# Expert phase: a small GpSimd instruction with its own tile and semaphore ahead of each accumulating row scatter, and simpler input preparation in the host wrapper

A Trainium2 kernel in raw Bass, reviewed for correctness before it was run.

## The reference

~~~python
import numpy as np
import jax
import jax.numpy as jnp
def _softmax(x, axis=-1):
    return jax.nn.softmax(x, axis=axis)
def _gelu(x):
    return jax.nn.gelu(x, approximate=True)
def _silu(x):
    return jax.nn.silu(x)
def _sigmoid(x):
    return jax.nn.sigmoid(x)
def _layernorm(x, axis=-1, eps=1e-05):
    m = jnp.mean(x, axis=axis, keepdims=True)
    v = jnp.var(x, axis=axis, keepdims=True)
    return (x - m) / jnp.sqrt(v + eps)
def _scatter_add(tgt, idx, src, axis=0):
    return tgt.at[idx].add(src)
def _segment_sum(src, seg, n):
    return jax.ops.segment_sum(src, seg, n)
kernel_name = 'mk_xattn_ffn_d1_seqx_r4_6858bc'
def setup_inputs(seed: int=0):
    np.random.seed(seed)
    _w = jnp.asarray
    def _rec_inputs():
        import jax
        import jax.numpy as jnp
        _rk = jax.random.key(seed)
        x = -0.0002928 + 1 * jax.random.normal(jax.random.fold_in(_rk, 1), (8, 256, 256), jnp.float32)
        _lenS = 256 - jax.random.randint(jax.random.fold_in(_rk, 7), (8,), 0, max(1, 256 // 4) + 1, jnp.int32)
        _lenS2 = 120 - jax.random.randint(jax.random.fold_in(_rk, 8), (8,), 0, max(1, 120 // 4) + 1, jnp.int32)
        _ctx_1024P = jax.random.normal(jax.random.fold_in(_rk, 11), (8, 16, 256), jnp.float32)
        _ctx_1024c = jax.random.dirichlet(jax.random.fold_in(_rk, 511), 0.3 * jnp.ones((16,), jnp.float32), (8, 120))
        _ctx_1024t = jnp.einsum('bsk,bkd->bsd', _ctx_1024c, _ctx_1024P)
        _ctx_1024t = _ctx_1024t * jax.lax.rsqrt(jnp.mean(jnp.square(_ctx_1024t)) + 1e-12) * 0.953939
        ctx_1024 = -1.39393e-06 + 0.999914 * (_ctx_1024t + 0.3 * jax.random.normal(jax.random.fold_in(_rk, 611), (8, 120, 256), jnp.float32))
        _validS = jnp.arange(256)[None, :] < _lenS[:, None]
        _validS2 = jnp.arange(120)[None, :] < _lenS2[:, None]
        _causal = jnp.tril(jnp.ones((256, 256), dtype=bool))
        mask_BxSxS2_bk1 = jnp.broadcast_to(_validS2[:, None, :], (8, 256, 120))
        return (x, ctx_1024, mask_BxSxS2_bk1)
    x, ctx_1024, mask_BxSxS2_bk1 = _rec_inputs()
    def _L0_xattn_setup():
        import jax, jax.numpy as jnp
        import numpy as np
        B, T, C = (2, 512, 256)
        H, DQK, DV = (16, 64, 64)
        def _split_heads(x, d):
            b, t, _ = x.shape
            return x.reshape(b, t, H, d).transpose(0, 2, 1, 3)
        key = jax.random.key(seed)
        ks = jax.random.split(key, 8)
        s = 0.03
        Q = jax.random.normal(ks[0], (B, T, C), jnp.float32)
        K = jax.random.normal(ks[1], (B, T, C), jnp.float32)
        V = jax.random.normal(ks[2], (B, T, C), jnp.float32)
        mask = jnp.broadcast_to(jnp.triu(jnp.ones((T, T), bool), 1), (B, T, T))
        Wq = jax.random.normal(ks[3], (C, H * DQK), jnp.float32) * s
        Wk = jax.random.normal(ks[4], (C, H * DQK), jnp.float32) * s
        Wv = jax.random.normal(ks[5], (C, H * DV), jnp.float32) * s
        Wo = jax.random.normal(ks[6], (H * DV, C), jnp.float32) * s
        bq = jnp.zeros((H * DQK,), jnp.float32)
        bk = jnp.zeros((H * DQK,), jnp.float32)
        bv = jnp.zeros((H * DV,), jnp.float32)
        bo = jnp.zeros((C,), jnp.float32)
        return {'Q': Q, 'K': K, 'V': V, 'mask': mask, 'Wq': Wq, 'bq': bq, 'Wk': Wk, 'bk': bk, 'Wv': Wv, 'bv': bv, 'Wo': Wo, 'bo': bo}
    _L0_xattn_all = _L0_xattn_setup()
    _L0_xattn_in = {k: v for k, v in _L0_xattn_all.items() if k in ('Wq', 'bq', 'Wk', 'bk', 'Wv', 'bv', 'Wo', 'bo')}
    del _L0_xattn_all
    def _L0_ffn_setup():
        import jax, jax.numpy as jnp
        import numpy as np
        B, S, H = (2, 512, 256)
        F = 1024
        E = 8
        TOP_K = 2
        SHARED_SCALE = 0.1
        EPS = 1e-09
        def _moe_forward(x3, Wg, W1, b1, W2, b2, Ws1, bs1, Ws2, bs2):
            b, s, h = x3.shape
            x = x3.reshape(-1, h)
            T = x.shape[0]
            logits = x @ Wg
            probs = jax.nn.softmax(logits, axis=-1)
            vals, idx = jax.lax.top_k(probs, TOP_K)
            weights = vals / (jnp.sum(vals, axis=-1, keepdims=True) + EPS)
            cw = jnp.zeros((T, E), dtype=x.dtype).at[jnp.arange(T)[:, None], idx].set(weights)
            hpre = jnp.einsum('th,ehf->tef', x, W1) + b1
            act = jax.nn.silu(hpre)
            y = jnp.einsum('tef,efh->teh', act, W2) + b2
            out = jnp.einsum('te,teh->th', cw, y)
            shared = jax.nn.silu(x @ Ws1 + bs1) @ Ws2 + bs2
            out = out + SHARED_SCALE * shared
            return out.reshape(b, s, h)
        key = jax.random.key(seed)
        ks = jax.random.split(key, 10)
        sc = 0.02
        return {'hidden_states': jax.random.normal(ks[0], (B, S, H), dtype=jnp.float32), 'Wg': jax.random.normal(ks[1], (H, E), dtype=jnp.float32) * sc, 'W1': jax.random.normal(ks[2], (E, H, F), dtype=jnp.float32) * sc, 'b1': jnp.zeros((E, F), dtype=jnp.float32), 'W2': jax.random.normal(ks[3], (E, F, H), dtype=jnp.float32) * sc, 'b2': jnp.zeros((E, H), dtype=jnp.float32), 'Ws1': jax.random.normal(ks[4], (H, F), dtype=jnp.float32) * sc, 'bs1': jnp.zeros((F,), dtype=jnp.float32), 'Ws2': jax.random.normal(ks[5], (F, H), dtype=jnp.float32) * sc, 'bs2': jnp.zeros((H,), dtype=jnp.float32)}
    _L0_ffn_all = _L0_ffn_setup()
    _L0_ffn_in = {k: v for k, v in _L0_ffn_all.items() if k in ('Wg', 'W1', 'b1', 'W2', 'b2', 'Ws1', 'bs1', 'Ws2', 'bs2')}
    del _L0_ffn_all
    return {'x': x, 'ctx_1024': ctx_1024, 'mask_BxSxS2_bk1': mask_BxSxS2_bk1, 'L0_xattn_Wq': _L0_xattn_in['Wq'], 'L0_xattn_bq': _L0_xattn_in['bq'], 'L0_xattn_Wk': _L0_xattn_in['Wk'], 'L0_xattn_bk': _L0_xattn_in['bk'], 'L0_xattn_Wv': _L0_xattn_in['Wv'], 'L0_xattn_bv': _L0_xattn_in['bv'], 'L0_xattn_Wo': _L0_xattn_in['Wo'], 'L0_xattn_bo': _L0_xattn_in['bo'], 'L0_ffn_Wg': _L0_ffn_in['Wg'], 'L0_ffn_W1': _L0_ffn_in['W1'], 'L0_ffn_b1': _L0_ffn_in['b1'], 'L0_ffn_W2': _L0_ffn_in['W2'], 'L0_ffn_b2': _L0_ffn_in['b2'], 'L0_ffn_Ws1': _L0_ffn_in['Ws1'], 'L0_ffn_bs1': _L0_ffn_in['bs1'], 'L0_ffn_Ws2': _L0_ffn_in['Ws2'], 'L0_ffn_bs2': _L0_ffn_in['bs2']}
def reference(x, ctx_1024, mask_BxSxS2_bk1, L0_xattn_Wq, L0_xattn_bq, L0_xattn_Wk, L0_xattn_bk, L0_xattn_Wv, L0_xattn_bv, L0_xattn_Wo, L0_xattn_bo, L0_ffn_Wg, L0_ffn_W1, L0_ffn_b1, L0_ffn_W2, L0_ffn_b2, L0_ffn_Ws1, L0_ffn_bs1, L0_ffn_Ws2, L0_ffn_bs2):
    import jax
    import jax.numpy as jnp
    def _L0_xattn_ref(Q, K, V, mask, Wq, bq, Wk, bk, Wv, bv, Wo, bo):
        import jax, jax.numpy as jnp
        import numpy as np
        B, T, C = (2, 512, 256)
        H, DQK, DV = (16, 64, 64)
        def _split_heads(x, d):
            b, t, _ = x.shape
            return x.reshape(b, t, H, d).transpose(0, 2, 1, 3)
        q = _split_heads(Q @ Wq + bq, DQK)
        k = _split_heads(K @ Wk + bk, DQK)
        v = _split_heads(V @ Wv + bv, DV)
        scores = jnp.einsum('bhqd,bhkd->bhqk', q, k) / jnp.sqrt(jnp.float32(DQK))
        scores = jnp.where(mask[:, None, :, :], -jnp.inf, scores)
        weights = jax.nn.softmax(scores, axis=-1)
        attn = jnp.einsum('bhqk,bhkd->bhqd', weights, v)
        out = attn.transpose(0, 2, 1, 3).reshape(Q.shape[0], Q.shape[1], H * DV)
        return out @ Wo + bo
    def _L0_ffn_ref(hidden_states, Wg, W1, b1, W2, b2, Ws1, bs1, Ws2, bs2):
        import jax, jax.numpy as jnp
        import numpy as np
        B, S, H = (2, 512, 256)
        F = 1024
        E = 8
        TOP_K = 2
        SHARED_SCALE = 0.1
        EPS = 1e-09
        def _moe_forward(x3, Wg, W1, b1, W2, b2, Ws1, bs1, Ws2, bs2):
            b, s, h = x3.shape
            x = x3.reshape(-1, h)
            T = x.shape[0]
            logits = x @ Wg
            probs = jax.nn.softmax(logits, axis=-1)
            vals, idx = jax.lax.top_k(probs, TOP_K)
            weights = vals / (jnp.sum(vals, axis=-1, keepdims=True) + EPS)
            cw = jnp.zeros((T, E), dtype=x.dtype).at[jnp.arange(T)[:, None], idx].set(weights)
            hpre = jnp.einsum('th,ehf->tef', x, W1) + b1
            act = jax.nn.silu(hpre)
            y = jnp.einsum('tef,efh->teh', act, W2) + b2
            out = jnp.einsum('te,teh->th', cw, y)
            shared = jax.nn.silu(x @ Ws1 + bs1) @ Ws2 + bs2
            out = out + SHARED_SCALE * shared
            return out.reshape(b, s, h)
        return _moe_forward(hidden_states, Wg, W1, b1, W2, b2, Ws1, bs1, Ws2, bs2)
    x = x + _L0_xattn_ref(_layernorm(x, axis=-1), ctx_1024, ctx_1024, mask_BxSxS2_bk1, L0_xattn_Wq, L0_xattn_bq, L0_xattn_Wk, L0_xattn_bk, L0_xattn_Wv, L0_xattn_bv, L0_xattn_Wo, L0_xattn_bo)
    x = x + _L0_ffn_ref(_layernorm(x, axis=-1), L0_ffn_Wg, L0_ffn_W1, L0_ffn_b1, L0_ffn_W2, L0_ffn_b2, L0_ffn_Ws1, L0_ffn_bs1, L0_ffn_Ws2, L0_ffn_bs2)
    return x
_drawn_inputs = setup_inputs
def setup_inputs(seed=0):
    import zlib
    import numpy as np
    out = dict(_drawn_inputs(seed))
    spreads = {'L0_xattn_bq': (0.0, 0.61),
     'L0_xattn_bk': (0.0, 0.8),
     'L0_xattn_bv': (0.0, 0.1),
     'L0_xattn_bo': (0.0, 0.1),
     'L0_ffn_b1': (0.0, 0.334),
     'L0_ffn_b2': (0.0, 0.1),
     'L0_ffn_bs1': (0.0, 0.8),
     'L0_ffn_bs2': (0.0, 0.8)}
    factors = {'L0_ffn_Ws1': 5.721, 'L0_ffn_Ws2': 5.41}
    for name, (base, spread) in spreads.items():
        noise = np.random.default_rng([zlib.crc32(name.encode()), seed]).standard_normal(out[name].shape)
        drawn = base * np.exp(spread * noise) if base else spread * noise
        out[name] = jnp.asarray(drawn.astype(out[name].dtype))
    for name, factor in factors.items():
        out[name] = (out[name] * factor).astype(out[name].dtype)
    return out
~~~

## The kernel before

This version passed the check below.

Parts that the change does not touch are left out, as marked.

~~~python
import concourse.bass as bass
from concourse import mybir
from contextlib import ExitStack
F32 = mybir.dt.float32
F32R = mybir.dt.float32r
BF16 = mybir.dt.bfloat16
I32 = mybir.dt.int32
U32 = mybir.dt.uint32
U8 = mybir.dt.uint8
ALU = mybir.AluOpType
ACT = mybir.ActivationFunctionType
AX = mybir.AxisListType
def xattn_moe_kernel(nc, x, ctx_in, mask, wq, bq, wk, bk, wv, bv, wo, bo,
                     wg, w1, b1, w2, b2, ws1, bs1, ws2, bs2, out):
    B, S, C = x.shape
    SK = ctx_in.shape[1]
    HD = wq.shape[1]
    D = 64
    P = 128
    KC = C // P
    PAIRS = HD // P
    TILES = B * S // P
    GB = 2
    G = B // GB
    GT = TILES // G
    QT = S // P
    GW = GT * P
    SK2 = 2 * SK
    VW = 3 * D
    EPS = 1e-5
    SHARED = 0.1
    NE = wg.shape[1]
    F = w1.shape[2]
    NBLK = 2 * TILES + NE - 1
    NOBODY = B * S
    ROW = C + 9
    MASKED = -1e30
    es = ExitStack()
    with es:
        def sem(name):
            return es.enter_context(nc.semaphore(name))
        def sb(name, shape, dt, stack=es):
            return stack.enter_context(nc.sbuf_tensor(name, shape, dt))
# ... lines 44 to 52 left out
        slots = nc.dram_tensor("slots", (NBLK * P, ROW), F32, kind="Internal").ap()
# ... lines 54 to 92 left out
        def pb(name):
            return ps.enter_context(nc.psum_tensor(name, [P, 512], F32))
# ... lines 95 to 98 left out
        names = """pad padded ve x2_kept bias_in mask_in ctx_in w_hi w_lo const zeros ln1 xbo xcopied xt ct
                   xt_hi xt_lo ct_hi ct_lo vp v_hi_s v_lo_s mb qk_q qk_k q_hi_s k_hi_s q_lo_s k_lo_s
                   sc mx sub ex sm rc nrm tp p_hi p_lo pv a_hi a_lo wo_d x2 ln2 dv_st dv_ag dv_rs""".split()
        s = {n: sem(n) for n in names}
        x_in = [sem(f"x_in{g}") for g in range(G)]
        wraw_in = [sem(f"wraw_in{i}") for i in range(4)]
        x_v = x.rearrange("b (t p) c -> p (b t) c", p=P)
        m_v = mask.rearrange("b (t p) k -> p (b t) k", p=P)
        w_views = [wv.rearrange("(k p) n -> p k n", p=P), wk.rearrange("(k p) n -> p k n", p=P),
                   wq.rearrange("(k p) n -> p k n", p=P), wo.rearrange("(k p) n -> p k n", p=P)]
        ctx_v = ctx_in.rearrange("b k c -> k b c")
        def w_of(i, lo, view=None):
            return (wt_lo if lo else wt_hi)[:, i, :].rearrange("p (k n) -> p k n", n=(w_views[i] if view is None else view).shape[2])
        def three(pe, o, st, mo, first, last):
            nc.tensor.matmul(o, st(0), mo(0), start=first, stop=False)
            nc.tensor.matmul(o, st(0), mo(1), start=False, stop=False)
            return nc.tensor.matmul(o, st(1), mo(0), start=False, stop=last)
        with nc.Block() as block:
            @block.sync
            def _(sp):
# ... lines 119 to 141 left out
                sp.wait_ge(s["padded"], 16)
            @block.gpsimd
            def _(pool):
                def rsqrt(stat):
                    pool.wait_ge(s["dv_ag"], stat * GT + GT)
                    nc.gpsimd.tensor_tensor(vareps[:, :], mv[:, :, 1], epst[:, :], ALU.add).then_inc(s["ve"], 1)
                    pool.wait_ge(s["ve"], stat + 1)
                    nc.gpsimd.tensor_tensor(rstd[:, :], vareps[:, :], mhalf[:, :], ALU.pow).then_inc(s["dv_rs"], 1)
                nc.gpsimd.memset(mhalf[:, :], -0.5).then_inc(s["zeros"], 1)
                nc.gpsimd.memset(epst[:, :], EPS).then_inc(s["zeros"], 1)
                nc.gpsimd.memset(ident[:, :], 0.0).then_inc(s["zeros"], 1)
                nc.gpsimd.memset(identb[:, :], 0.0).then_inc(s["zeros"], 1)
                pool.wait_ge(s["zeros"], 4)
                for m in (ident, identb):
                    nc.gpsimd.affine_select(out=m[:, :], in_=m[:, :], compare_op=ALU.not_equal, fill=1.0, base=0,
                                            pattern=[[-1, P]], channel_multiplier=1).then_inc(s["const"], 1)
                for z in (k_hi, k_lo, v_hi, v_lo):
                    nc.gpsimd.memset(z[:].bitcast(F32), 0.0).then_inc(s["const"], 1)
                for g in range(G):
                    rsqrt(g)
                for i in range(4):
                    pool.wait_ge(s["w_hi"], i + 1)
                    nc.gpsimd.tensor_tensor(wt_lo[:, i, :], stage[:, i % 2, :], wt_hi[:, i, :].bitcast(F32),
                                            ALU.subtract).then_inc(s["w_lo"], 1)
                    if i == 0:
                        pool.wait_ge(s["bias_in"], 64)
                pool.wait_ge(s["w_lo"], 4)
                nc.gpsimd.memset(padrow[:, :], 0.0).then_inc(s["pad"], 1)
                pool.wait_ge(s["pad"], 1)
                nc.gpsimd.memset(padrow[:, C:C + 1].bitcast(I32), NOBODY).then_inc(s["pad"], 1)
                for t in range(G):
                    pool.wait_ge(s["ln1"], t + 1)
                    nc.gpsimd.tensor_tensor(xall[:, t * GT:(t + 1) * GT, :], xall[:, t * GT:(t + 1) * GT, :],
                                            bo_bc[:, :].rearrange("p (a c) -> p a c", a=1).broadcast_to([P, GT, C]),
                                            ALU.add).then_inc(s["xbo"], 1)
                with pool.Fori(0, G) as g:
                    pool.wait_ge(s["xt"], g * KC)
                    nc.gpsimd.tensor_copy(xhat[:, :, :], xrows[:, bass.ds(g * GT, GT), 0:C]).then_inc(s["xcopied"], 1)
                    for p in range(PAIRS):
                        for b in range(GB):
                            pool.wait_ge(s["rc"], (g * PAIRS + p) * GB + b + 1)
                            pt = pr[:, p % 2, b * QT:(b + 1) * QT, :, :]
                            nc.gpsimd.tensor_tensor(
                                pt, pt, rsum[:, p % 2, b * QT:(b + 1) * QT, :].rearrange("p t (h a) -> p t h a", a=1)
                                .broadcast_to([P, QT, 2, SK]), ALU.mult).then_inc(s["nrm"], 1)
                    pool.wait_ge(s["x2"], g * 2 + 2)
                    nc.gpsimd.tensor_copy(xall[:, bass.ds(g * GT, GT), :], x2g).then_inc(s["x2_kept"], 1)
                    rsqrt(g + G)
            @block.scalar
# ... lines 191 to 249 left out
            def _(dve):
# ... lines 251 to 267 left out
                with dve.Fori(0, G) as g:
# ... lines 269 to 289 left out
                    def qk_lo(p):
                        dve.wait_ge(s["q_hi_s"], g * PAIRS + p + 1)
                        nc.vector.scalar_tensor_tensor(out=q_lo[:, :], in0=bank_q[:, :], scalar=bqk[:, 0, p:p + 1],
                                                       in1=q_hi[:, :].bitcast(F32), op0=ALU.add, op1=ALU.subtract).then_inc(s["q_lo_s"], 1)
                        dve.wait_ge(s["k_hi_s"], 2 * (g * PAIRS + p + 1))
                        for e in range(2):
                            r = slice(e * D, (e + 1) * D)
                            nc.vector.scalar_tensor_tensor(
                                out=k_lo[r, :, e * SK:(e + 1) * SK],
                                in0=bank_k[r, 0:GB * SK].rearrange("p (b k) -> p b k", b=GB), scalar=bqk[r, 1, p:p + 1],
                                in1=k_hi[r, :, e * SK:(e + 1) * SK].bitcast(F32), op0=ALU.add, op1=ALU.subtract).then_inc(s["k_lo_s"], 1)
                    def max_sub(p):
                        n = g * PAIRS + p
# ... lines 303 to 314 left out
                    def sums(p):
                        n = g * PAIRS + p
                        for b in range(GB):
                            dve.wait_ge(s["ex"], n * GB + b + 1)
                            nc.vector.tensor_reduce(ssum[:, p % 2, b * QT:(b + 1) * QT, :],
                                                    pr[:, p % 2, b * QT:(b + 1) * QT, :, :], AX.X, ALU.add).then_inc(s["sm"], 1)
                            dve.wait_ge(s["sm"], n * GB + b + 1)
                            nc.vector.reciprocal(rsum[:, p % 2, b * QT:(b + 1) * QT, :],
# ... lines 323 to 329 left out
                    def a_lo(p):
                        dve.wait_ge(s["a_hi"], g * PAIRS + p + 1)
                        nc.vector.scalar_tensor_tensor(out=aT_lo[:, p, :], in0=bank_o[:, :], scalar=bqk[:, 2, p:p + 1],
                                                       in1=aT_hi[:, p, :].bitcast(F32), op0=ALU.add, op1=ALU.subtract).then_inc(s["a_lo"], 1)
                    qk_lo(0)
                    for p in range(PAIRS):
# ... lines 336 to 345 left out
                    for h in range(2):
# ... lines 347 to 352 left out
                        nc.vector.tensor_tensor(x2g[:, 2 * h:2 * h + 2, :],
                                                (bank_m, bank_k)[h][:, :].rearrange("p (t c) -> p t c", t=2), xa,
                                                ALU.add).then_inc(s["x2"], 1)
                    dve.wait_ge(s["x2"], g * 2 + 2)
                    norm(lambda t: x2g[:, t, :], "ln2", g + G,
# ... lines 358 to 465 left out
        NF = F // P
        TE = TILES * NE
# ... lines 468 to 500 left out
        r.close()
        s.update({n: sem(n) for n in """zt_in ztp z_hi z_lo wgin wsh_hi wsh_lo lgt rexp rdve rpre rios
                  wsin bsin xb2 hp silu h_hi h_lo yp ysum outst scat iot rowsready placed routed""".split()})
        ws_in = [sem(f"ws_in{i}") for i in range(2)]
        ws_views = [ws1.rearrange("(k p) n -> p k n", p=P), ws2.rearrange("(k p) n -> p k n", p=P)]
        at_assign = []
        zbanks = [bank_q, bank_k, bank_m, bank_o]
        with nc.Block() as block:
            @block.sync
            def _(sp):
# ... lines 511 to 516 left out
                sp.wait_ge(s["outst"], 16 * G)
            @block.gpsimd
            def _(pool):
                nc.gpsimd.iota(iotas[:, 0:NE], pattern=[[-1, NE]], base=NE, channel_multiplier=0).then_inc(s["iot"], 1)
                nc.gpsimd.iota(iotas[:, NE:NE + TILES], pattern=[[P, TILES]], base=0, channel_multiplier=1).then_inc(s["iot"], 1)
                nc.gpsimd.iota(iotas[:, NE + TILES:], pattern=[[1, NBLK]], base=0, channel_multiplier=0).then_inc(s["iot"], 1)
                nc.gpsimd.memset(onesb[:, :], 1.0).then_inc(s["iot"], 1)
                nc.gpsimd.memset(ones8[:, :], 1.0).then_inc(s["iot"], 1)
                nc.gpsimd.memset(reset[:, :, :], 1.0).then_inc(s["iot"], 1)
                pool.wait_ge(s["iot"], 6)
                nc.gpsimd.affine_select(out=below[:, :], in_=onesb[:, :], compare_op=ALU.is_gt, fill=0.0, base=0,
                                        pattern=[[1, P]], channel_multiplier=-1).then_inc(s["iot"], 1)
                nc.gpsimd.memset(reset[:, :, 0:1], 0.0).then_inc(s["iot"], 1)
                for i in range(2):
                    pool.wait_ge(s["wsh_hi"], i + 1)
                    nc.gpsimd.tensor_tensor(wt_lo[:, i, :], stage[:, i, :], wt_hi[:, i, :].bitcast(F32),
                                            ALU.subtract).then_inc(s["wsh_lo"], 1)
                pool.wait_ge(s["placed"], 1)
                for t in range(TILES):
                    for c in range(2):
                        nc.gpsimd.indirect_dma_start(
                            out=slots, out_offset=bass.IndirectOffsetOnAxis(ap=place[:, c, t:t + 1].bitcast(U32), axis=0),
                            in_=xrows[:, t, :], in_offset=None).then_inc(s["scat"], 16)
                pool.wait_ge(s["scat"], 2 * TILES * 16)
            @block.scalar
            def _(act):
# ... lines 543 to 567 left out
            def _(dve):
                steps = [0]
                def link(ins):
                    steps[0] += 1
                    ins.then_inc(s["rdve"], 1)
                    dve.wait_ge(s["rdve"], steps[0])
                def over(v, n):
                    return v.rearrange("p (t a) -> p t a", a=1).broadcast_to([P, v.shape[1], n])
                dve.wait_ge(s["wgin"], 17)
                nc.vector.tensor_tensor(wg_lo[:, :, :], wg_raw[:, :, :], wg_hi[:, :, :].bitcast(F32), ALU.subtract).then_inc(s["wgin"], 1)
                for j in range(G * KC):
                    dve.wait_ge(s["z_hi"], j + 1)
                    c = slice((j // KC) * GW, (j // KC + 1) * GW)
                    nc.vector.tensor_tensor(zT_lo[:, j % KC, c], zbanks[j % 4][:, :], zT_hi[:, j % KC, c].bitcast(F32), ALU.subtract).then_inc(s["z_lo"], 1)
                lg = bank_t[0][:, 0:TE].rearrange("p (t e) -> p t e", e=NE)
                dve.wait_ge(s["lgt"], 1)
                link(nc.vector.tensor_reduce(rm["m"][:, :], lg, AX.X, ALU.max))
                link(nc.vector.tensor_tensor(rt["d"][:, :, :], lg, over(rm["m"][:, :], NE), ALU.subtract))
                dve.wait_ge(s["rexp"], 1)
                link(nc.vector.tensor_reduce(rm["sum"][:, :], rt["p"][:, :, :], AX.X, ALU.add))
                link(nc.vector.reciprocal(rm["rs"][:, :], rm["sum"][:, :]))
                link(nc.vector.tensor_tensor(rt["p"][:, :, :], rt["p"][:, :, :], over(rm["rs"][:, :], NE), ALU.mult))
                dve.wait_ge(s["iot"], 8)
                link(nc.vector.tensor_copy(falling[:, :], iotas[:, 0:NE]))
                link(nc.vector.tensor_copy(xrows[:, :, C].bitcast(I32), iotas[:, NE:NE + TILES]))
                link(nc.vector.tensor_copy(blockno[:, :], iotas[:, NE + TILES:]))
                fall = falling[:, :].rearrange("p (a e) -> p a e", a=1).broadcast_to([P, TILES, NE])
                def pick(prob, m, t, oh):
                    link(nc.vector.tensor_reduce(m, prob, AX.X, ALU.max))
                    link(nc.vector.tensor_tensor(rt["eq"][:, :, :], prob, over(m, NE), ALU.is_equal))
                    link(nc.vector.tensor_tensor(rt["eq"][:, :, :], rt["eq"][:, :, :], fall, ALU.mult))
                    link(nc.vector.tensor_reduce(t, rt["eq"][:, :, :], AX.X, ALU.max))
                    link(nc.vector.tensor_tensor(oh, fall, over(t, NE), ALU.is_equal))
                pick(rt["p"][:, :, :], rm["m1"][:, :], rm["t1"][:, :], rt["oh1"][:, :, :])
                link(nc.vector.scalar_tensor_tensor(out=rt["p2"][:, :, :], in0=rt["oh1"][:, :, :], scalar=-2.0,
                                                    in1=rt["p"][:, :, :], op0=ALU.mult, op1=ALU.add))
                pick(rt["p2"][:, :, :], rm["m2"][:, :], rm["t2"][:, :], rt["oh2"][:, :, :])
                link(nc.vector.tensor_tensor(assign[:, :, :].rearrange("p e t -> p t e"), rt["oh1"][:, :, :], rt["oh2"][:, :, :], ALU.add))
                at_assign.append(steps[0])
                link(nc.vector.scalar_tensor_tensor(out=rm["den"][:, :], in0=rm["m1"][:, :], scalar=1e-9,
                                                    in1=rm["m2"][:, :], op0=ALU.add, op1=ALU.add))
                link(nc.vector.reciprocal(rm["rden"][:, :], rm["den"][:, :]))
                link(nc.vector.tensor_tensor(rm["w1"][:, :], rm["m1"][:, :], rm["rden"][:, :], ALU.mult))
                link(nc.vector.tensor_tensor(rm["w2"][:, :], rm["m2"][:, :], rm["rden"][:, :], ALU.mult))
                link(nc.vector.tensor_tensor(rt["eq"][:, :, :], rt["oh1"][:, :, :], over(rm["w1"][:, :], NE), ALU.mult))
                link(nc.vector.tensor_tensor(rt["tmp"][:, :, :], rt["oh2"][:, :, :], over(rm["w2"][:, :], NE), ALU.mult))
                link(nc.vector.tensor_tensor(xrows[:, :, C + 1:C + 1 + NE], rt["eq"][:, :, :], rt["tmp"][:, :, :], ALU.add))
                dve.wait_ge(s["rpre"], 1)
                pre = bank_t[1][:, 0:TE].rearrange("p (e t) -> p e t", t=TILES)
                tot = bank_t[1][:, TE:2 * TE].rearrange("p (e t) -> p e t", t=TILES)
                flat1 = lambda v: v.rearrange("p e t -> p (e t)")
                link(nc.vector.tensor_tensor_scan(flat1(inc[:, :, :]), flat1(reset[:, :, :]), bank_t[1][:, TE:2 * TE], 0.0, ALU.mult, ALU.add))
                link(nc.vector.tensor_scalar(cnti[:, :], inc[:, :, TILES - 1], float(P - 1), None, ALU.add))
                link(nc.vector.tensor_scalar(cnti[:, :], cnti[:, :], 7, None, ALU.arith_shift_right))
                link(nc.vector.tensor_copy(blocks[:, :], cnti[:, :]))
                link(nc.vector.tensor_tensor_scan(ends[:, :], ones8[:, :], blocks[:, :], 0.0, ALU.mult, ALU.add))
                link(nc.vector.tensor_tensor(starts[:, :], ends[:, :], blocks[:, :], ALU.subtract))
                link(nc.vector.tensor_tensor(pos[:, :, :], inc[:, :, :], tot, ALU.subtract))
                link(nc.vector.tensor_tensor(pos[:, :, :], pos[:, :, :], pre, ALU.add))
                link(nc.vector.scalar_tensor_tensor(out=pos[:, :, :], in0=over(starts[:, :], TILES), scalar=float(P),
                                                    in1=pos[:, :, :], op0=ALU.mult, op1=ALU.add))
                for c in range(2):
                    link(nc.vector.tensor_tensor(rt["tmp"][:, :, :], rt[("oh1", "oh2")[c]][:, :, :],
                                                 pos[:, :, :].rearrange("p e t -> p t e"), ALU.mult))
                    link(nc.vector.tensor_reduce(rm[("p1", "p2")[c]][:, :], rt["tmp"][:, :, :], AX.X, ALU.add))
                    link(nc.vector.tensor_copy(place[:, c, :], rm[("p1", "p2")[c]][:, :]))
                nc.vector.tensor_copy(startsi[:, :], starts[:, :]).then_inc(s["placed"], 1)
                link(nc.vector.tensor_tensor(cmpb[:, :, :], over(blockno[:, :], NE - 1),
                                             starts[:, 1:NE].rearrange("p (a e) -> p a e", a=1).broadcast_to([P, NBLK, NE - 1]), ALU.is_ge))
                link(nc.vector.tensor_reduce(ebf[:, :], cmpb[:, :, :], AX.X, ALU.add))
                link(nc.vector.tensor_copy(ebi[:, 0, :], ebf[:, :]))
                link(nc.vector.tensor_scalar(ebi[:, 1, :], ebi[:, 0, :], 1, None, ALU.bitwise_and))
                dve.wait_ge(s["bsin"], 32)
                nc.vector.tensor_scalar(bs2_bc[:, :], bs2_bc[:, :], SHARED, None, ALU.mult).then_inc(s["xb2"], 1)
                dve.wait_ge(s["xb2"], 1)
                for g in range(G):
                    nc.vector.tensor_tensor(xall[:, g * GT:(g + 1) * GT, :], xall[:, g * GT:(g + 1) * GT, :],
                                            bs2_bc[:, :].rearrange("p (a c) -> p a c", a=1).broadcast_to([P, GT, C]),
                                            ALU.add).then_inc(s["xb2"], 1)
                dve.wait_ge(s["xb2"], 1 + G)
                with dve.Fori(0, G) as g:
                    for f in range(NF):
                        dve.wait_ge(s["h_hi"], g * NF + f + 1)
                        nc.vector.tensor_tensor(hT_lo[:, f, :], sh[:, f % 2, :], hT_hi[:, f, :].bitcast(F32), ALU.subtract).then_inc(s["h_lo"], 1)
                    for h in range(2):
                        dve.wait_ge(s["yp"], 2 * g + h + 1)
                        xa = xall[:, bass.ds(g * GT + 2 * h, 2), :].rearrange("p t c -> p (t c)")
                        nc.vector.scalar_tensor_tensor(out=xa, in0=(bank_m, bank_o)[h][:, :], scalar=SHARED, in1=xa,
                                                       op0=ALU.mult, op1=ALU.add).then_inc(s["ysum"], 1)
            @block.tensor
            def _(pe):
                for j in range(G * KC):
                    k, c = j % KC, j // KC
                    if j >= 4:
                        pe.wait_ge(s["z_lo"], j - 3)
                    for t in range(GT):
                        last = nc.tensor.transpose(zbanks[j % 4][:, t * P:(t + 1) * P], xrows[:, c * GT + t, k * P:(k + 1) * P], ident[:, :])
                    last.then_inc(s["ztp"], 1)
                pe.wait_ge(s["z_lo"], G * KC)
                pe.wait_ge(s["wgin"], 18)
                for t in range(TILES):
                    for k in range(KC):
                        last = three(pe, bank_t[0][:, t * NE:(t + 1) * NE], lambda lo: (zT_lo if lo else zT_hi)[:, k, t * P:(t + 1) * P],
                                     lambda lo: (wg_lo if lo else wg_hi)[:, k, :], k == 0, k == KC - 1)
                last.then_inc(s["lgt"], 1)
                def prefix():
                    pe.wait_ge(s["iot"], 8)
                    pe.wait_ge(s["rdve"], at_assign[0])
                    a = assign[:, :, :].rearrange("p e t -> p (e t)")
                    nc.tensor.matmul(bank_t[1][:, 0:TE], below[:, :], a, start=True, stop=True)
                    nc.tensor.matmul(bank_t[1][:, TE:2 * TE], onesb[:, :], a, start=True, stop=True).then_inc(s["rpre"], 1)
                prefix()
                pe.wait_ge(s["wsh_lo"], 2)
                with pe.Fori(0, G) as g:
                    for f in range(NF):
                        n = g * NF + f
                        pe.wait_ge(s["silu"], n - 1 if f else g * NF)
                        for k in range(KC):
                            last = three(pe, bank_s[f % 2][:, :], lambda lo: w_of(0, lo, ws_views[0])[:, k, f * P:(f + 1) * P],
                                         lambda lo: (zT_lo if lo else zT_hi)[:, k, bass.ds(g * GW, GW)], k == 0, k == KC - 1)
                        last.then_inc(s["hp"], 1)
                    pe.wait_ge(s["h_lo"], (g + 1) * NF)
                    for h in range(2):
                        pe.wait_ge(s["ysum"], 2 * g)
                        for t in range(2):
                            for f in range(NF):
                                q = slice((2 * h + t) * P, (2 * h + t + 1) * P)
                                last = three(pe, (bank_m, bank_o)[h][:, t * C:(t + 1) * C], lambda lo: (hT_lo if lo else hT_hi)[:, f, q],
                                             lambda lo: w_of(1, lo, ws_views[1])[:, f, :], f == 0, f == NF - 1)
                        last.then_inc(s["yp"], 1)
        U = 4
        e_ = ExitStack()
        we1 = sb("we1", [P, 2, KC, F], F32, e_)
        we2 = sb("we2", [P, 2, NF, C], F32, e_)
        b1_bc = sb("b1_bc", [P, 2, F], F32, e_)
        b2_bc = sb("b2_bc", [P, NE, C], F32, e_)
        xs = sb("xs", [P, U, ROW], F32, e_)
        xsT = sb("xsT", [P, 2, KC, P], F32, e_)
        hb = sb("hb", [P, 2, F], F32, e_)
        hbT = sb("hbT", [P, NF, P], F32, e_)
        yb = sb("yb", [P, 2, C], F32, e_)
        yw = sb("yw", [P, 2, C], F32, e_)
        e_.close()
        s.update({n: sem(n) for n in "b2in we_in we_ready xsT_p xsT_c g1 hbias hsilu hT_p hTc_act hTc_dve g2 yadd yw_s added".split()})
        xs_in = [sem(f"xs_in{i}") for i in range(U)]
        bank_h, bank_x, bank_y, bank_hT = bank_s, bank_q, bank_m, bank_t
        LOOP = (NBLK - 3) // U
        def steps(eng, step):
            with eng.Fori(0, LOOP) as j:
                for u in range(U):
                    step(U * j + u, u, U, j)
            for i in range(U * LOOP, NBLK):
                step(i, i % U, NBLK - 1 - i, i // U)
        with nc.Block() as block:
            @block.sync
            def _(sp):
                sp.dma_start(b2_bc[:, :, :], b2.rearrange("(a e) c -> a e c", a=1).broadcast_to([P, NE, C])).then_inc(s["b2in"], 16)
                for e in range(NE):
                    if e >= 2:
                        sp.wait_ge(s["g2"], sp.value_load(startsi[0:1, e - 1:e], min_val=0, max_val=NBLK))
                    sp.dma_start(we1[:, e % 2, :, :], w1[e].rearrange("(k p) n -> p k n", p=P)).then_inc(s["we_in"], 16)
                    sp.dma_start(we2[:, e % 2, :, :], w2[e].rearrange("(k p) n -> p k n", p=P)).then_inc(s["we_in"], 16)
                    sp.dma_start(b1_bc[:, e % 2, :], b1[e:e + 1, :].broadcast_to([P, F])).then_inc(s["we_in"], 16)
                    sp.wait_ge(s["we_in"], 48 * (e + 1))
                    sp.sem_inc(s["we_ready"], 1)
            @block.gpsimd
            def _(pool):
                last_token = pool.to_reg(B * S - 1)
                def step(i, u, left, turn):
                    pool.wait_ge(s["yw_s"], i + 1)
                    pool.wait_ge(s["added"], 16 * i)
                    nc.gpsimd.indirect_dma_start(
                        out=out_f, out_offset=bass.IndirectOffsetOnAxis(ap=xs[:, u, C:C + 1].bitcast(U32), axis=0),
                        in_=yw[:, u % 2, :], in_offset=None, bounds_check=last_token, oob_is_err=False,
                        compute_op=ALU.add).then_inc(s["added"], 16)
                steps(pool, step)
                pool.wait_ge(s["added"], 16 * NBLK)
            @block.scalar
            def _(act):
                def load(i, u):
                    act.dma_start(xs[:, u, :], slots[bass.ds(i * P, P), :]).then_inc(xs_in[u], 16)
                def silu(i, u):
                    for h in range(2):
                        act.wait_ge(s["hbias"], 2 * i + h + 1)
                        hv = hb[:, u % 2, h * 512:(h + 1) * 512]
                        nc.scalar.activation(hv, hv, ACT.Silu).then_inc(s["hsilu"], 1)
                def rows_t(i, u):
                    act.wait_ge(s["xsT_p"], i + 1)
                    nc.scalar.activation(xsT[:, u % 2, :, :], bank_x[:, 0:KC * P], ACT.Copy).then_inc(s["xsT_c"], 1)
                def step(i, u, left, turn):
                    act.wait_ge(s["hT_p"], 2 * i + 1)
                    nc.scalar.activation(hbT[:, 0:NF // 2, :], bank_hT[0][:, :], ACT.Copy).then_inc(s["hTc_act"], 1)
                    if left >= 1:
                        silu(i + 1, u + 1)
                    if left >= 2:
                        rows_t(i + 2, u + 2)
                    if left >= 3:
                        act.wait_ge(s["added"], 16 * i)
                        load(i + 3, (u + 3) % U)
                for i in range(3):
                    load(i, i)
                rows_t(0, 0)
                silu(0, 0)
                rows_t(1, 1)
                steps(act, step)
            @block.vector
            def _(dve):
                def bias(i, u):
                    slot = dve.value_load(ebi[0:1, 1, bass.ds(i, 1)], min_val=0, max_val=1)
                    for h in range(2):
                        dve.wait_ge(s["g1"], 2 * i + h + 1)
                        nc.vector.tensor_tensor(hb[:, u % 2, h * 512:(h + 1) * 512], bank_h[h][:, :],
                                                b1_bc[:, bass.ds(slot, 1), h * 512:(h + 1) * 512].rearrange("p a n -> p (a n)"),
                                                ALU.add).then_inc(s["hbias"], 1)
                def step(i, u, left, turn):
                    dve.wait_ge(s["hT_p"], 2 * i + 2)
                    nc.vector.tensor_copy(hbT[:, NF // 2:, :].rearrange("p f q -> p (f q)"), bank_hT[1][:, :]).then_inc(s["hTc_dve"], 1)
                    if left >= 1:
                        bias(i + 1, u + 1)
                    e = dve.value_load(ebi[0:1, 0, bass.ds(i, 1)], min_val=0, max_val=NE - 1)
                    dve.wait_ge(s["g2"], i + 1)
                    nc.vector.tensor_tensor(yb[:, u % 2, :], bank_y[:, 0:C], b2_bc[:, bass.ds(e, 1), :].rearrange("p a c -> p (a c)"),
                                            ALU.add).then_inc(s["yadd"], 1)
                    dve.wait_ge(s["added"], 16 * i)
                    dve.wait_ge(s["yadd"], i + 1)
                    nc.vector.tensor_scalar(yw[:, u % 2, :], yb[:, u % 2, :], xs[:, u, bass.ds(e + (C + 1), 1)], None,
                                            ALU.mult).then_inc(s["yw_s"], 1)
                dve.wait_ge(s["b2in"], 16)
                bias(0, 0)
                steps(dve, step)
            @block.tensor
            def _(pe):
                def rows_t(i, u, at):
                    pe.wait_ge(xs_in[u], 16 * (at + 1))
                    pe.wait_ge(s["xsT_c"], i)
                    for k in range(KC):
                        last = nc.tensor.transpose(bank_x[:, k * P:(k + 1) * P], xs[:, u, k * P:(k + 1) * P], ident[:, :])
                    last.then_inc(s["xsT_p"], 1)
                def up(i, u):
                    e = pe.value_load(ebi[0:1, 0, bass.ds(i, 1)], min_val=0, max_val=NE - 1)
                    slot = pe.value_load(ebi[0:1, 1, bass.ds(i, 1)], min_val=0, max_val=1)
                    pe.wait_ge(s["we_ready"], e + 1)
                    pe.wait_ge(s["xsT_c"], i + 1)
                    for h in range(2):
                        pe.wait_ge(s["hbias"], 2 * i)
                        for k in range(KC):
                            last = nc.tensor.matmul(bank_h[h][:, :], xsT[:, u % 2, k, :],
                                                    we1[:, bass.ds(slot, 1), k, h * 512:(h + 1) * 512].rearrange("p a n -> p (a n)"),
                                                    start=k == 0, stop=k == KC - 1)
                        last.then_inc(s["g1"], 1)
                def step(i, u, left, turn):
                    pe.wait_ge(s["hTc_act"], i)
                    pe.wait_ge(s["hTc_dve"], i)
                    for h in range(2):
                        pe.wait_ge(s["hsilu"], 2 * i + h + 1)
                        for f in range(NF // 2):
                            o = (h * NF // 2 + f) * P
                            last = nc.tensor.transpose(bank_hT[h][:, f * P:(f + 1) * P], hb[:, u % 2, o:o + P], ident[:, :])
                        last.then_inc(s["hT_p"], 1)
                    if left >= 1:
                        up(i + 1, u + 1)
                    if left >= 2:
                        rows_t(i + 2, (u + 2) % U, turn + (u + 2) // U)
                    slot = pe.value_load(ebi[0:1, 1, bass.ds(i, 1)], min_val=0, max_val=1)
                    pe.wait_ge(s["hTc_act"], i + 1)
                    pe.wait_ge(s["hTc_dve"], i + 1)
                    pe.wait_ge(s["yadd"], i)
                    for f in range(NF):
                        last = nc.tensor.matmul(bank_y[:, 0:C], hbT[:, f, :], we2[:, bass.ds(slot, 1), f, :].rearrange("p a c -> p (a c)"),
                                                start=f == 0, stop=f == NF - 1)
                    last.then_inc(s["g2"], 1)
                rows_t(0, 0, 0)
                up(0, 0)
                rows_t(1, 1, 0)
                steps(pe, step)
_INS = ['x', 'ctx_1024', 'mask_BxSxS2_bk1'] + ['L0_xattn_' + n for n in ('Wq', 'bq', 'Wk', 'bk', 'Wv', 'bv', 'Wo', 'bo')] \
    + ['L0_ffn_' + n for n in ('Wg', 'W1', 'b1', 'W2', 'b2', 'Ws1', 'bs1', 'Ws2', 'bs2')]
def kernel(**inputs):
    import numpy as _np
    import concourse.bacc as _bacc
    from concourse import mybir as _mybir
    from concourse.bass_utils import run_bass_kernel_spmd as _run
    nc = _bacc.Bacc("TRN2", target_bir_lowering=False, num_devices=1)
    arrays, args = {}, []
    for name in _INS:
        a = _np.ascontiguousarray(inputs[name])
        if a.dtype == _np.bool_:
            a = a.view(_np.uint8)
        arrays[f"in_{name}"] = a
        args.append(nc.dram_tensor(f"in_{name}", a.shape, _mybir.dt.from_np(a.dtype), kind="ExternalInput").ap())
    shape = inputs['x'].shape
    out = nc.dram_tensor("out_dram", shape, _mybir.dt.float32, kind="ExternalOutput").ap()
    xattn_moe_kernel(nc, *args, out)
    r = _run(nc, [arrays], core_ids=[0])
    return r.results[0]["out_dram"]
~~~

## The change

The expert phase ends each block of 128 routed rows with an indirect accumulating DMA into the output, issued from GpSimd. This version puts one small GpSimd add on a private [128, 1] tile in front of each of those DMAs, chained by a new semaphore `nopped`, and leaves the block's arithmetic as it was. The host wrapper now hands every input array over in its own dtype and lets `from_np` choose the DRAM dtype.

~~~diff
--- before.py
+++ after.py
@@ -705,11 +705,12 @@
         xsT = sb("xsT", [P, 2, KC, P], F32, e_)
         hb = sb("hb", [P, 2, F], F32, e_)
         hbT = sb("hbT", [P, NF, P], F32, e_)
         yb = sb("yb", [P, 2, C], F32, e_)
+        nop = sb("nop", [P, 1], F32, e_)
         yw = sb("yw", [P, 2, C], F32, e_)
         e_.close()
-        s.update({n: sem(n) for n in "b2in we_in we_ready xsT_p xsT_c g1 hbias hsilu hT_p hTc_act hTc_dve g2 yadd yw_s added".split()})
+        s.update({n: sem(n) for n in "b2in we_in we_ready xsT_p xsT_c g1 hbias hsilu hT_p hTc_act hTc_dve g2 yadd yw_s added nopped".split()})
         xs_in = [sem(f"xs_in{i}") for i in range(U)]
         bank_h, bank_x, bank_y, bank_hT = bank_s, bank_q, bank_m, bank_t
         LOOP = (NBLK - 3) // U
         def steps(eng, step):
@@ -731,12 +732,15 @@
                     sp.wait_ge(s["we_in"], 48 * (e + 1))
                     sp.sem_inc(s["we_ready"], 1)
             @block.gpsimd
             def _(pool):
+                nc.gpsimd.memset(nop[:, :], 0.0).then_inc(s["nopped"], 1)
                 last_token = pool.to_reg(B * S - 1)
                 def step(i, u, left, turn):
                     pool.wait_ge(s["yw_s"], i + 1)
                     pool.wait_ge(s["added"], 16 * i)
+                    pool.wait_ge(s["nopped"], i + 1)
+                    nc.gpsimd.tensor_tensor(nop[:, :], nop[:, :], nop[:, :], ALU.add).then_inc(s["nopped"], 1)
                     nc.gpsimd.indirect_dma_start(
                         out=out_f, out_offset=bass.IndirectOffsetOnAxis(ap=xs[:, u, C:C + 1].bitcast(U32), axis=0),
                         in_=yw[:, u % 2, :], in_offset=None, bounds_check=last_token, oob_is_err=False,
                         compute_op=ALU.add).then_inc(s["added"], 16)
@@ -850,10 +854,8 @@
     nc = _bacc.Bacc("TRN2", target_bir_lowering=False, num_devices=1)
     arrays, args = {}, []
     for name in _INS:
         a = _np.ascontiguousarray(inputs[name])
-        if a.dtype == _np.bool_:
-            a = a.view(_np.uint8)
         arrays[f"in_{name}"] = a
         args.append(nc.dram_tensor(f"in_{name}", a.shape, _mybir.dt.from_np(a.dtype), kind="ExternalInput").ap())
     shape = inputs['x'].shape
     out = nc.dram_tensor("out_dram", shape, _mybir.dt.float32, kind="ExternalOutput").ap()
~~~

## The check

The check is the build for the chip, then a run in the instruction-level simulator with its race detector on. The run must end, and the outputs must be finite and agree with the reference within bounds. The ways it can end:

A. it passes
B. a data race: two accesses to the same memory (SBUF, PSUM or DRAM) that nothing orders, a PSUM bank conflict among them
C. a semaphore race: a wait that different increments can meet, or an increment or clear that is not ordered with a wait and can change what the wait sees
D. deadlock or hang: instructions wait on each other for ever, whether the build finds the cycle, the simulator stops, or the run times out
E. NaN or inf turns up in an output or on the way
F. wrong values: finite, but they differ from the reference by more than the check allows
G. a read of memory that was never written or still holds another tile's data, or an access out of bounds
H. the build refuses the kernel: no space, an operand or instruction that the hardware rules do not allow, or a check of the builder such as low-precision accumulation
I. the chip stops the program with an error

## The review, before the run

**Semaphore `nopped`.** The memset `nc.gpsimd.memset(nop[:, :], 0.0).then_inc(s["nopped"], 1)` brings it to 1. Step i waits for i + 1, and its add then raises it to i + 2.
- Step 0 waits for 1, which only the memset can supply. Step 1 waits for 2, which needs the memset and add 0.
- With B·S = 2048, TILES is 16, NBLK is 2·16 + 8 − 1 = 39 and LOOP is 9. The `Fori` covers i = 0..35 as `U * j + u`, and the tail covers 36..38.
- The last add leaves the count at 40. All 40 increments come from Pool, and each add is issued only after the previous one has completed. No wait can be met by a wrong increment.

**Tile `nop`.** Only Pool touches it. Each add reads and writes the same [P, 1] bytes, and `pool.wait_ge(s["nopped"], i + 1)` orders it behind the previous write. The Trainium skill's GPSIMD Engine Reference warns that consecutive Pool instructions are not a barrier between cores. Here a wait stands between them, and each core stays on its own partitions. The memset precedes the first read, and 0 + 0 stays 0, so neither NaN nor an unwritten read arises.

**Address reuse.** `nop` lies in the `e_` region, which may cover tiles of the earlier phases. The memset runs without a wait at the start of the third block, so it relies on the block boundary. The existing `b2_bc` DMA and the first `xs` loads rely on it in the same way. Outstanding transfers of the second block are closed by `pool.wait_ge(s["scat"], 2 * TILES * 16)` and `sp.wait_ge(s["outst"], 16 * G)`.

**Space and alignment.** `nop` needs 4 bytes per partition plus padding, and `yw` moves up by that amount. `yw` is fp32 and needs only 4-byte alignment. The `e_` tiles come to about 70 KiB, so overflow would require the old layout to end almost exactly at the limit.

**The scatter's ordering.** The DMA reads `yw[:, u % 2, :]` and the row ids in `xs`.
- The waits on `yw_s` ≥ i + 1 and `added` ≥ 16·i still precede it in Pool's stream. They now also precede the add.
- If the builder folds one wait into the add, the nearest is `nopped`, and the two that matter stay ahead of the DMA.
- DVE's rewrite of `yw` waits for `added` ≥ 16·i before step i. That covers the scatter of i − 2, which used the same slot.
- ScalarE's reload of `xs` slot (i + 3) % 4 has the same wait, which covers scatter i − 1.

**Deadlock.** The new wait depends on Pool alone and precedes nothing that feeds it. The final `pool.wait_ge(s["added"], 16 * NBLK)` is still met by 39 DMAs of 16 each.

**Operands.** The add uses the positional form of the other GpSimd `tensor_tensor` calls, on fp32 SBUF. No PSUM bank is touched. Named semaphores rise from 106 to 107 of the 256 on the core.

**Least trust: the wrapper.** The mask is a bool array, and the lines that viewed it as `uint8` are gone. Everything now rests on `_mybir.dt.from_np(a.dtype)` for `bool`.
- If it returns the one-byte unsigned type, the bytes 0 and 1 are identical, the mask DMA sees the dtype it saw before, and nothing changes.
- If it has no entry for bool, construction stops before any instruction exists.
- If it gives another type, a mask DMA from sync would need a cast. The skill's DMA page allows casts only from GpSimd.
- No line shown settles this. A one-byte mapping is the natural choice, and dropping the conversion in so finished a kernel suggests that it was redundant.

**Numerics.** No value that reaches `out` passes through `nop`, so results match the earlier version if the mask bytes arrive unchanged.

Chances: A 73%, B 4%, C 2%, D 2%, E 1%, F 2%, G 1%, H 14%, I 1%.
Forecast: A

## The result

The version passed the check.

## An earlier try

An earlier version of this change failed with a data race:

~~~text
RaceCondition: Single-core race (core 0)
READ(nop) without proper synchronization with prior op WRITE(nop) which is Pool instruction #157, but this READ is only synchronized with Pool instructions through #156.
Prior Instruction I-2687 :  PL TensorTensor wait:S[added]>=R[Pool_tmp_2684] out=[dt.float32@nop_set:[[1, 128], [1, 1]]] in=[dt.float32@nop_set:[[1, 128], [1, 1]], dt.float32@nop_set:[[1, 128], [1, 1]]] op=AluOpType.add 
Current Instruction I-2695 :  PL TensorTensor wait:S[added]>=R[Pool_tmp_2692] out=[dt.float32@nop_set:[[1, 128], [1, 1]]] in=[dt.float32@nop_set:[[1, 128], [1, 1]], dt.float32@nop_set:[[1, 128], [1, 1]]] op=AluOpType.add 
~~~

From that version to this one:

~~~diff
--- before.py
+++ after.py
@@ -728,24 +728,24 @@
                         sp.wait_ge(s["g2"], sp.value_load(startsi[0:1, e - 1:e], min_val=0, max_val=NBLK))
                     sp.dma_start(we1[:, e % 2, :, :], w1[e].rearrange("(k p) n -> p k n", p=P)).then_inc(s["we_in"], 16)
                     sp.dma_start(we2[:, e % 2, :, :], w2[e].rearrange("(k p) n -> p k n", p=P)).then_inc(s["we_in"], 16)
                     sp.dma_start(b1_bc[:, e % 2, :], b1[e:e + 1, :].broadcast_to([P, F])).then_inc(s["we_in"], 16)
                     sp.wait_ge(s["we_in"], 48 * (e + 1))
                     sp.sem_inc(s["we_ready"], 1)
             @block.gpsimd
             def _(pool):
                 nc.gpsimd.memset(nop[:, :], 0.0).then_inc(s["nopped"], 1)
-                pool.wait_ge(s["nopped"], 1)
                 last_token = pool.to_reg(B * S - 1)
                 def step(i, u, left, turn):
                     pool.wait_ge(s["yw_s"], i + 1)
                     pool.wait_ge(s["added"], 16 * i)
-                    nc.gpsimd.tensor_tensor(nop[:, :], nop[:, :], nop[:, :], ALU.add)
+                    pool.wait_ge(s["nopped"], i + 1)
+                    nc.gpsimd.tensor_tensor(nop[:, :], nop[:, :], nop[:, :], ALU.add).then_inc(s["nopped"], 1)
                     nc.gpsimd.indirect_dma_start(
                         out=out_f, out_offset=bass.IndirectOffsetOnAxis(ap=xs[:, u, C:C + 1].bitcast(U32), axis=0),
                         in_=yw[:, u % 2, :], in_offset=None, bounds_check=last_token, oob_is_err=False,
                         compute_op=ALU.add).then_inc(s["added"], 16)
                 steps(pool, step)
                 pool.wait_ge(s["added"], 16 * NBLK)
             @block.scalar
             def _(act):
                 def load(i, u):
~~~

## Which parts matter

Each of these was run through the same check:

- the change without its part at lines 735 to 735 (from `last_token = pool.to_reg(B * S - 1)`) of the kernel before: deadlocked ("DeadlockException: Deadlock detected! / simulate(): machine quiescent with 6 timeline(s) still parked — deadlock: /   core 0 I-2588: parked on SemWait { wait: SyncWait { sync_type: semaphore, id: 197, ant_name: Some("g2"), wait_mode: sem_ge_reg, wait_value: None, wait_reg: Some("SP_tmp_load_startsi_2578") }, receive_overhead_ns: 0 }")
- the change without its part at lines 739 to 739 (from `nc.gpsimd.indirect_dma_start(`) of the kernel before: passed the check

## Why

**The add on `nop`.** Each add after the first reads and rewrites the bytes that the add before it wrote. `pool.wait_ge(s["nopped"], i + 1)` orders the two, because every add ends in `.then_inc(s["nopped"], 1)`.

The memset brings the count to 1, and add i takes it from i + 1 to i + 2. With NBLK = 39, steps 0..35 run in the `Fori` and 36..38 in the tail. The last wait asks for 39 and the count ends at 40. Only Pool increments `nopped`, and each increment comes after the wait that the previous one met, so the count cannot run ahead.

**The earlier try decides this point.** It waited once for the memset and gave the adds neither an increment nor a wait on one another. The race detector stopped it: "READ(nop) without proper synchronization with prior op WRITE(nop) which is Pool instruction #157". Both instructions printed are Pool adds on `nop`, so neither program order on one engine nor equal partitions satisfied the check.

Both carry `wait:S[added]`, so `added` did not close the pair either. From the code, `added` counts completed scatters. It is no completion signal of the add issued ahead of the scatter. In the present version the add reports its own completion.

**The first count.** In Pool's stream the memset stands before `last_token`. Step 0's wait for 1 comes later, and the add comes after that wait. With the memset left out, only the add could raise `nopped`, and it stands behind the wait for that rise, so Pool waits for itself.

The run without it deadlocked. The line printed is SP parked on `g2`, which by the code is downstream:
- With no scatter, `added` stays 0. In step 1, ScalarE and VectorE stop at `wait_ge(s["added"], 16 * i)`.
- The load of block 4 stands behind ScalarE's wait. In step 2, PE's `rows_t` waits for that load, ahead of step 2's `g2` increment.
- SP's wait on `g2` stands before its loads for an expert e ≥ 2, and PE's `g2` increment ends each step, so SP waits for PE.

This chain is read from the code. The message names only SP's wait among six parked timelines.

**The scatter.** The waits on `yw_s` and `added` still precede the DMA in Pool's stream, so `yw` is ready and two accumulating scatters do not overlap. The run without the wait and the add passed, so the result does not need them. No value of `nop` reaches `out`.

**The mask.** The wrapper no longer views bool as `uint8`. The earlier try has the same wrapper lines and reached the Pool adds of the third block, and this version passed. If the check goes through this wrapper, the bool mask neither stops the build nor spoils the values. Neither the type that `from_np` returns for bool nor the mask's DMA is shown. Restoring the `uint8` view in this version is not run.

**Not settled.** Where `nop` lies in SBUF is not shown. The pass covers its reuse of earlier phases' bytes only for this layout.

## On a chip

The pass leaves open what 39 extra Pool adds cost in time and whether the bool mask input is accepted by a run on a chip; nothing shown covers either. The ordering of the adds does rest on a skill page, the GPSIMD Engine Reference, which asks for a wait on the producer's completion semaphore where one Pool instruction reads partitions that another core wrote. Here each core stays on its own partitions, so that wait is at least as strict as the page asks.

## The review in hindsight

The forecast was right, and the step that decided it was the count of `nopped`: "Step i waits for i + 1, and its add then raises it to i + 2", together with the remark that each add is issued only after the previous one has completed. That is the ordering whose absence made the earlier try race.

The same paragraph says of step 0's wait "which only the memset can supply". The run without the memset bore that out.

The side remark that "each core stays on its own partitions" would not have been enough alone. The earlier try's adds also stayed on the same [128, 1] bytes and were refused. The review did not rest on it, since it named the wait first.

Placing the least trust in the wrapper was reasonable, because nothing printed gives the result of `from_np` for bool. Its reason for still passing, that the dropped conversion "suggests that it was redundant", was a guess and not a check.

One small slip, unless a line left out creates another, is that the printed lines create 105 named semaphores before the change and 106 after it, not 106 and 107. It has no effect.

## What to carry to other kernels

When a change adds repeated instructions that read and write one tile on one engine other than TensorE, check that each one is ordered behind the one before it by a wait or an explicit drain; here each add increments a semaphore and the next one waits for that count. Program order, or a wait on some other operation's semaphore, did not satisfy the race detector here. Then check who supplies the first count: if the only increment stands behind the wait in the same stream, the engine waits for itself. The parked wait that is reported may belong to a different engine.
